# A change to a kernel

A Trainium2 kernel in raw Bass. Each change is traced through the code before it is run; then its result is given, and at the end why.

## The inputs

The reference program's inputs, by name, type and shape:

~~~text
x: float32 [8, 128, 512]
ctx_4096: float32 [8, 128, 512]
pos_BxS2: int32 [8, 128]
mask_BxSxS2_bk0: bool [8, 128, 128]
mask_Bx1x4096_ff1: float32 [8, 1, 512]
mask_BxSxS2_ik0: int32 [8, 128, 128]
L0_xattn_position_bias: float32 [32, 128, 128]
L0_xattn_ln_weight: float32 [512]
L0_xattn_w_q: float32 [4096, 512]
L0_xattn_w_k: float32 [4096, 512]
L0_xattn_w_v: float32 [4096, 512]
L0_xattn_w_out: float32 [512, 4096]
L0_ffn_W_base: float32 [512, 512]
L0_ffn_b_base: float32 [512]
L0_ffn_W_router: float32 [8, 512]
L0_ffn_b_router: float32 [8]
L0_ffn_lora_A: float32 [8, 512, 16]
L0_ffn_lora_B: float32 [8, 16, 512]
L1_xattn_Wq: float32 [64, 128]
L1_xattn_bq: float32 [64]
L1_xattn_Wk: float32 [64, 128]
L1_xattn_bk: float32 [64]
L1_xattn_Wv: float32 [64, 128]
L1_xattn_bv: float32 [64]
L1_xattn_Wo: float32 [128, 64]
L1_xattn_bo: float32 [128]
L1_ffn_weight: int8 [512, 512]
L1_ffn_weight_scales: float16 [512]
L1_ffn_bias: float16 [1, 512]
L2_xattn_Wq: float32 [512, 4096]
L2_xattn_Wk: float32 [512, 1024]
L2_xattn_Wv: float32 [512, 1024]
L2_xattn_Wo: float32 [4096, 512]
L2_ffn_w1: float32 [1376, 512]
L2_ffn_w2: float32 [1376, 512]
L2_ffn_w3: float32 [512, 1376]
L3_xattn_Wq: float32 [512, 4096]
L3_xattn_Wk: float32 [512, 1024]
L3_xattn_Wv: float32 [512, 1024]
L3_xattn_Wo: float32 [4096, 512]
L3_xattn_q_norm_w: float32 [128]
L3_xattn_k_norm_w: float32 [128]
L3_ffn_A_w: float32 [512, 512]
L3_ffn_B_w: float32 [512, 512]
L3_ffn_Wq_w: float32 [16, 512]
L3_ffn_keys: float32 [64, 16]
~~~

## The kernel

This version passes the check below. Parts that the changes do not touch are left out, as marked.

~~~python
import math
from contextlib import ExitStack
import numpy as np
import concourse.bass as bass
from concourse import mybir
F32 = mybir.dt.float32
F32R = mybir.dt.float32r
BF16 = mybir.dt.bfloat16
F16 = mybir.dt.float16
I32 = mybir.dt.int32
I8 = mybir.dt.int8
U8 = mybir.dt.uint8
# ... lines 13 to 15 left out
P = 128
NB = 8
D = 512
DC = D // P
NT = NB * P
BANK = 512
H = 32
HI, LO = 0, 1
# ... lines 24 to 32 left out
class Steps:
    def __init__(self, engine, sem, base=0):
        self.engine, self.sem, self.base, self.n = engine, sem, base, 0
# ... lines 36 to 38 left out
    def wait(self):
        self.engine.wait_ge(self.sem, self.base + self.n)
class Stage:
    def __init__(self, nc, name):
        self.nc, self.name, self.ctx, self.sems = nc, name, ExitStack(), []
# ... lines 44 to 47 left out
    def sb(self, name, shape, dt=F32):
        return self.ctx.enter_context(self.nc.sbuf_tensor(f"{self.name}_{name}", shape, dt))
# ... lines 50 to 55 left out
def mm3(nc, out, lhs, rhs, first=True, last=True):
    for i, (a, b) in enumerate(PASSES):
        ins = nc.tensor.matmul(out, lhs(a), rhs(b), start=first and i == 0, stop=last and i == 2)
    return ins
def load_stage(nc, x, ident, ctx_t, x_in, ident_in, ctxt_in):
    st = Stage(nc, "load")
# ... lines 62 to 64 left out
    with nc.Block() as block:
# ... lines 66 to 77 left out
        def _(dve):
            for c in range(DC):
                dve.wait_ge(hi_done, c + 1)
                nc.vector.tensor_tensor(ctx_t[:, LO, c, :], raw[:, c, :],
                                        ctx_t[:, HI, c, :].bitcast(F32), ALU.subtract).then_inc(lo_done, 1)
            dve.wait_ge(lo_done, DC)
    st.close()
class Norm:
    def __init__(self, st, space):
        space = space[:, 0:11 * NB].rearrange("p (i b) -> p i b", b=NB)
        self.stats = space[:, 0:6, :].rearrange("p i b -> p (i b)").rearrange("p (b i) -> p b i", i=6)
        self.mv = space[:, 6:8, :].rearrange("p i b -> p (i b)").rearrange("p (b i) -> p b i", i=2)
        self.var, self.rstd, self.half = space[:, 8, :], space[:, 9, :], space[:, 10, :]
        self.var_ready, self.rstd_ready = st.sem("var_ready"), st.sem("rstd_ready")
        self.half_set = st.sem("half_set")
# ... lines 93 to 109 left out
class TransposedNorm:
    def __init__(self, nc, st, x, ident, h_t, banks, space, h, lnw_in=None, h2=None, sq=None):
        self.nc, self.x, self.ident, self.h_t, self.lnw_in, self.h, self.h2, self.sq = nc, x, ident, h_t, lnw_in, h, h2, sq
        self.tp = [bank.rearrange("p (c n) -> p c n", c=DC) for bank in banks]
        self.norm = Norm(st, space)
        self.rms = lnw_in is not None
        self.src = h2 if self.rms else h
        self.h_ready, self.tp_ready, self.hi_done, self.lo_done, self.own = (
            st.sem(n) for n in ("h_ready", "tp_ready", "hi_done", "lo_done", "norm_own"))
        if self.rms:
            self.ssq, self.ms, self.r2, self.lnw = (space[:, (i + 11) * NB:(i + 11) * NB + n]
                                                    for i, n in enumerate((NB, NB, NB, DC)))
            self.lnw_loaded, self.ssq_ready, self.ms_ready, self.r2_ready, self.ln_ready = (
                st.sem(n) for n in ("lnw_loaded", "ssq_ready", "rms_ready", "r2_ready", "ln_ready"))
# ... lines 124 to 134 left out
    def on_vector(self, dve):
# ... lines 136 to 154 left out
        for b in range(NB):
# ... lines 156 to 158 left out
            hi = self.h_t[:, HI, :, b * P:(b + 1) * P].bitcast(F32)
# ... lines 160 to 176 left out
    def on_scalar(self, act):
# ... lines 178 to 186 left out
        for b in range(NB):
# ... lines 188 to 190 left out
            if self.rms:
                for c in range(DC):
                    ins = nc.scalar.activation(dst[:, c, :], tile[:, c, :], ACT.Copy, scale=self.lnw[:, c:c + 1])
# ... lines 194 to 196 left out
class Place:
    def __init__(self, g, per, n):
        self.before = g * per + n if n or not isinstance(g, int) else g * per
        self.through = g * per + (n + 1)
        self.slot = n % 2
        self.turn = g * (per // 2) + (n // 2 + 1)
# ... lines 203 to 211 stand in the diff
        self.vcols = self.kvh * P
        self.v_per = BANK // self.vcols
        self.v_tiles = NB * kvb // self.v_per
        self.s_tiles = NB * self.keys // BANK
        self.b_per_s = NB // self.s_tiles
    def q_keys(self, head):
        return [("q", head, 0), ("q", head, 1)]
    def k_keys(self):
        if self.qknorm:
            return [("kt", t) for t in range(4)]
        return [("k", h, half) for h in range(self.kvh) for half in range(2)]
    def v_keys(self):
        return [] if self.qknorm else [("v", t) for t in range(self.v_tiles)]
    def joint_keys(self, ss=()):
        kv, kt = [("kv", n) for n in range(8)], [("kt", t) for t in range(4)]
        return list(ss) + kv[0:4] + kt[0:1] + kv[4:6] + kt[1:2] + kv[6:8] + kt[2:3] + kt[3:4]
    def in_segment(self, j, last):
        return not (last and j + 2 >= self.hpg), not (last and j == self.hpg - 1), not last and j == self.hpg - 1
    def first_a(self):
        order = []
        for head in (0, 1):
            order += self.q_keys(head) + ([("ss", head)] if self.qknorm else [])
        return order + (self.joint_keys() if self.qknorm else self.k_keys() + self.v_keys())
    def segment_a(self, j, last=False):
        q_next, _, kv_next = self.in_segment(j, last)
        q = self.q_keys(j + 2) if q_next else []
        out = [("o", j, b) for b in range(NB)] if (j + 1) % self.out_every == 0 else []
# ... lines 239 to 272 left out
class Share:
    def __init__(self, first, sizes, left, at):
        self.first, self.sizes, self.left, self.at = first, sizes, left, at
        assert sum(map(sum, at.values())) == NF4_STEPS * len(sizes) and left <= sizes[0]
# ... lines 277 to 285 left out
class Rounding:
    SCALE = 2.0 ** 60
    zero = NF4_CODE.index(0.0)
    def __init__(self, nc, st, flat_in, rounded, share, groups):
        code = np.array(NF4_CODE, np.float32)
        bounds = ((code[:-1] + code[1:]) * np.float32(0.5)).astype(np.float32)
        above = np.nextafter(bounds, np.float32(np.inf))
        self.terms = [(float(above[i]), float(code[i])) if i < self.zero else (float(bounds[i]), float(code[i + 1]))
                      for i in range(15)]
        self.nc, self.flat_in, self.rounded, self.groups, self.share = nc, flat_in, rounded, groups, share
        self.sizes, self.per_group = share.sizes, sum(share.sizes)
        cols = self.sizes[0] * NF4_BLOCK
        self.w = st.sb("nf_w", [P, cols])
        self.t = st.sb("nf_t", [P, 2, cols], BF16)
        self.acc = st.sb("nf_acc", [P, cols])
        self.top = st.sb("nf_top", [P, self.sizes[0]])
        self.inv = st.sb("nf_inv", [P, self.sizes[0]])
        self.shifts = st.sb("nf_shifts", [P, 15])
        (self.loaded, self.stored, self.shifts_set, self.own, self.v_ready, self.t_ready, self.t_used, self.done) = (
            st.sem(n) for n in ("nf_loaded", "nf_stored", "nf_shifts_set", "nf_own", "nf_v_ready", "nf_t_ready",
                                "nf_t_used", "nf_done"))
    def piece(self, g, n, last):
        before = sum(self.sizes[:n])
# ... lines 309 to 313 left out
    def set_up_on_vector(self, dve):
        dve.sem_inc(self.t_used, 2)
        dve.sem_inc(self.done, 1)
    def load(self, act, column, blocks):
        cols = blocks * NF4_BLOCK
        act.dma_start(self.w[:, 0:cols], self.flat_in[:, bass.ds(column, cols)]).then_inc(self.loaded, 16)
# ... lines 320 to 323 left out
    def store(self, act, number, column, blocks):
        cols = blocks * NF4_BLOCK
        act.wait_ge(self.done, number + 2)
        act.dma_start(self.rounded[:, bass.ds(column, cols)], self.acc[:, 0:cols]).then_inc(self.stored, 16)
    def on_scalar(self, act, g, last, first, end):
        for step in range(first, end):
            n, i = step // NF4_STEPS, step % NF4_STEPS
            number, column, blocks = self.piece(g, n, last)
            m = g * (15 * len(self.sizes)) + (15 * n + i - 1)
            cols = blocks * NF4_BLOCK
# ... lines 334 to 348 left out
            act.wait_ge(self.t_used, m + 1)
            self.nc.scalar.activation(self.t[:, (15 * n + i - 1) % 2, 0:cols], self.w[:, 0:cols], ACT.Identity,
                                      bias=self.shifts[:, i - 1:i], scale=self.SCALE).then_inc(self.t_ready, 1)
    def on_vector(self, dve, g, last, first, end):
        nc = self.nc
        for step in range(first, end):
            n, i = step // NF4_STEPS, step % NF4_STEPS
            number, _, blocks = self.piece(g, n, last)
            m = g * (15 * len(self.sizes)) + (15 * n + i - 1)
            cols = blocks * NF4_BLOCK
# ... lines 359 to 375 left out
            if i == NF4_STEPS - 1:
                dve.wait_ge(self.t_used, m + 2)
# ... lines 378 to 389 left out
            else:
                dve.wait_ge(self.t_used, m + 2)
                ins = nc.vector.scalar_tensor_tensor(acc, t, c, acc, inner, outer)
            ins.then_inc(self.t_used, 1)
    def finish(self, act):
        act.wait_ge(self.stored, (len(self.sizes) * (self.groups - 1) + 2) * 16)
class SideSteps:
    def __init__(self, emit, engine, g, last):
        self.emit, self.engine, self.g, self.last, self.at = emit, engine, g, last, 0
# ... lines 399 to 403 left out
def attention_stage(nc, plan, x, ident, ctx_t, h_t, pieces_in, mask_in=None, bias_in=None, rope_sb=None, kq_norm_in=None,
                    nf4=None, lnw_in=None):
    st = Stage(nc, plan.name)
    hpg, keys, kvh, kvb = plan.hpg, plan.keys, plan.kvh, plan.kvb
    rope, qknorm = plan.rope, plan.qknorm
# ... lines 409 to 413 left out
    if qknorm:
        wkv = st.sb("wkv", [P, 2, DC, 2, P], F32R)
    else:
        wk = st.sb("wk", [P, kvh, 2, DC, P], F32R)
        wv = st.sb("wv", [P, 2, DC, kvh, P], F32R)
    early = Stage(nc, plan.name + "_norm")
    norm_space = [early.sb("space", [P, 15 * NB]), early.sb("h", [P, NB, D])]
# ... lines 421 to 432 stand in the diff
    inv = st.sb("inv", [P, 2, NB])
    if masked:
        neg = st.sb("neg", [P, NB, P], BF16)
        words = prob[:, 1, :, 0:mask_in.shape[2]].bitcast(I32)
        mask = words if mask_in.shape[2] == P else words.bitcast(U8)
        mask_loaded, s_used = st.sem("mask_loaded"), st.sem("s_used")
# ... lines 439 to 444 left out
    if rope:
        cos, sin = rope_sb
        rot = st.sb("rot", [P, 4, 2, BANK])
        rot_ready, rot_sum, rot_hi, rot_lo = (st.sem(n) for n in ("rot_ready", "rot_sum", "rot_hi", "rot_lo"))
    if qknorm:
        q2 = st.sb("q2", [P, NT])
# ... lines 451 to 457 left out
        half_ = st.sb("half", [P, NB])
        ones = st.sb("ones", [P, 1])
        kqw = st.sb("kqw", [P, 2])
        kw = st.sb("kw", [P, 1])
        kqw_loaded, sq_done, ms_ready, rs_ready, kn_ready = (
            st.sem(n) for n in ("kqw_loaded", "sq_done", "ms_ready", "rs_ready", "kn_ready"))
    pa = st.ps("pa", [P, 2, BANK])
    pscore = st.ps("pscore", [P, 2, BANK])
    ptr = st.ps("ptr", [P, 2, BANK])
    pout = st.ps("pout", [P, 2, BANK])
    raw_loaded = [st.sem("raw_loaded0"), st.sem("raw_loaded1")]
    (split_done, a_ready, a_hi, a_used, s_ready, shift_ready, exp_done, inv_ready, norm_done,
     t_ready, t_hi, t_used, o_ready, o_hi, o_used, own, pool_set, pool_own) = (st.sem(n) for n in (
# ... lines 471 to 480 left out
        steps = SideSteps(rounding.on_scalar if emit_name == "scalar" else rounding.on_vector, engine, g, last)
# ... lines 482 to 488 left out
    class Orders:
        def __init__(self, g=None, last=False):
            first = g is None
            self.a_keys = plan.first_a() if first else plan.a_order(last)
            w_keys = plan.first_w() if first else plan.w_order(last)
            at = 0 if first else g
            def places(keys, first_n, group_n):
                return {k: Place(at, group_n, i + (0 if first else first_n)) for i, k in enumerate(keys)}
            fa, ga = plan.first_a(), plan.a_order()
            self.a = places(self.a_keys, len(fa), len(ga))
            self.hi = places(plan.hi_of(self.a_keys), len(plan.hi_of(fa)), len(plan.hi_of(ga)))
            self.ms = places(plan.ms_of(self.a_keys), len(plan.ms_of(fa)), len(plan.ms_of(ga)))
            self.rot = places(plan.rot_of(self.a_keys), len(plan.rot_of(fa)), len(plan.rot_of(ga)))
            self.w = places(w_keys, n_first_w, n_group_w)
# ... lines 503 to 506 left out
    with nc.Block() as block:
        @block.sync
        def _(sp):
# ... lines 510 to 528 left out
            def group(g, last):
                w = Orders(g, last).w
                for j in range(hpg):
                    for key in plan.segment_w(j, last):
                        load_piece(w[key])
                    if biased and plan.in_segment(j, last)[0]:
                        sp.wait_ge(bias_ready, g * hpg + (j + 1))
# ... lines 536 to 538 left out
        def _(pool):
            def split_piece(key, place, steps):
                src = raw[:, place.slot, :]
# ... lines 542 to 545 left out
                if kind != "o":
                    src = src.rearrange("p (c n) -> p c n", c=DC)
                pool.wait_ge(raw_loaded[place.slot], place.turn * 16)
                pool.sem_inc(piece_seen, 1)
                steps.mark(nc.gpsimd.tensor_scalar(dst(HI), src, 1.0, 0.0, ALU.mult, ALU.add))
                steps.wait()
                nc.gpsimd.tensor_tensor(dst(LO), src, dst(HI).bitcast(F32), ALU.subtract).then_inc(split_done, 1)
# ... lines 553 to 569 left out
            def sum_rotated(key, place):
                tile = key[2] + (2 if key[0] == "k" else 0)
                pool.wait_ge(rot_ready, place.through)
                nc.gpsimd.tensor_tensor(rot[:, tile, 0, :], rot[:, tile, 0, :], rot[:, tile, 1, :],
                                        ALU.add).then_inc(rot_sum, 1)
            def inverse_root(key, place):
                pool.wait_ge(ms_ready, place.through)
                if key[0] == "ss":
                    src, dst = qms[:, key[1] % 2, :], qsc[:, key[1] % 2, :]
                    nc.gpsimd.tensor_tensor(dst, src, half_[:, :], ALU.pow).then_inc(rs_ready, 1)
                else:
                    src, dst = kms[:, key[1], :], krs[:, key[1], :]
                    nc.gpsimd.tensor_tensor(dst, src, half_[:, 0:4], ALU.pow).then_inc(rs_ready, 1)
            norm.on_gpsimd(pool)
            if qknorm:
# ... lines 585 to 587 left out
                nc.gpsimd.tensor_tensor(kw[:, :], kqw[:, 0:1], kqw[:, 1:2], ALU.mult).then_inc(pool_set, 1)
# ... lines 589 to 598 left out
            for key, place in o.w.items():
                if key == ("q", 2):
                    pool.wait_ge(a_ready, o.a["q", 0, 1].through)
# ... lines 602 to 612 left out
            def group(g, last):
                o = Orders(g, last)
                steps = Steps(pool, pool_own, g * n_group_w + n_first_w)
                for j in range(hpg):
# ... lines 617 to 624 left out
                    for n, key in enumerate(pieces + [None]):
# ... lines 626 to 632 left out
                        if key[0] == "o" and plan.out_every == 2 and j % 2 == 0:
                            if j > 0:
                                pool.wait_ge(a_ready, o.a["o", j - 1, NB - 1].through)
                            elif not (isinstance(g, int) and g == 0):
                                pool.wait_ge(a_ready, g * n_group_a + (n_first_a - len(plan.v_keys())))
                        if key[0] == "q" and j > 0:
                            pool.wait_ge(a_ready, o.a["q", j + 1, 1].through)
# ... lines 640 to 652 left out
        def _(pe):
            def tile_of_a(place):
                if place.filled:
                    pe.wait_ge(a_used, place.last_but_one)
# ... lines 657 to 677 left out
            def keys_and_values(o, key):
                out = tile_of_a(o.a[key])
                for i, src in enumerate((ctx_t, h_t)):
                    for c in range(DC):
                        ins = mm3(nc, out[:, i * 2 * P:(i + 1) * 2 * P], lambda p: src[:, p, c, key[1] * P:(key[1] + 1) * P],
# ... lines 683 to 690 left out
            def values(o):
                for key in plan.v_keys():
                    out = tile_of_a(o.a[key])
                    for i in range(plan.v_per):
                        n = key[1] * plan.v_per + i
                        b, src = n // kvb, (ctx_t, h_t)[n % kvb]
                        for c in range(DC):
                            ins = mm3(nc, out[:, i * plan.vcols:(i + 1) * plan.vcols],
                                      lambda p: src[:, p, c, b * P:(b + 1) * P],
                                      lambda p: wv[:, p, c, :, :], c == 0, c == DC - 1)
                    ins.then_inc(a_ready, 1)
            def score_tiles(slot, kv_head, head, tiles):
                for t in tiles:
                    if not (isinstance(head, int) and head * NS + t < 2):
# ... lines 705 to 713 stand in the diff
                flat = prob[:, j % 2, :, :].rearrange("p b k -> p (b k)")
                pe.wait_ge(t_used, head * NS + (t + 1))
                for i in range(4):
                    ins = nc.tensor.transpose(ptr[:, t % 2, i * P:(i + 1) * P],
                                              flat[:, t * BANK + i * P:t * BANK + (i + 1) * P], ident[:, :])
                ins.then_inc(t_ready, 1)
            def weighed(j, head, n):
                col = (j if plan.own_kv else 0) * P
                pe.wait_ge(o_used, head * 2 + (n + 1))
                for t in range(n * NS // 2, (n + 1) * NS // 2):
                    pe.wait_ge(t_used, head * NS + (t + 3))
                    for i in range(bps):
# ... lines 726 to 734 stand in the diff
                for b in batches:
                    out = tile_of_a(o.a["o", j, b])
                    for i in heads:
                        ins = mm3(nc, out, lambda p: ot[:, i % plan.out_every, p, b * P:(b + 1) * P],
                                  lambda p: wo[:, i % 2, p, :], i == heads[0], i == heads[-1])
                    ins.then_inc(a_ready, 1)
            def parts_ready(o, key):
                if rope:
                    pe.wait_ge(rot_lo, o.rot[key].through)
                else:
                    pe.wait_ge(a_used, o.a[key].through)
            norm.on_tensor(pe)
            o = Orders()
            if qknorm:
                pe.wait_ge(pool_set, n_set)
            for head in (0, 1):
                pe.wait_ge(split_done, o.w["q", head].through)
                query_half(o, head, 0)
                query_half(o, head, 1)
                if qknorm:
                    query_squares(o, head, 2 * (head + 1))
            pe.wait_ge(split_done, o.w["k", 0, kvh - 1].through)
            if qknorm:
                pe.wait_ge(split_done, o.w["v", 0, 0].through)
# ... lines 759 to 763 left out
            else:
# ... lines 765 to 767 left out
                pe.wait_ge(split_done, o.w["v", 0, kvh - 1].through)
                values(o)
            def group(g, last):
                o = Orders(g, last)
                for j in range(hpg):
# ... lines 773 to 776 left out
                    kv_head = (j + 1) % hpg if plan.own_kv else 0
# ... lines 778 to 781 left out
                    if j == 0:
                        pe.wait_ge(a_used, g * n_group_a + n_first_a)
                        if rope:
                            pe.wait_ge(rot_lo, g * n_group_rot + n_first_rot)
# ... lines 786 to 789 left out
                    if q_next:
                        pe.wait_ge(split_done, o.w["q", j + 2].through if j else g * n_group_w + n_first_w)
# ... lines 792 to 803 left out
                    else:
                        weighed(j, head, 1)
                        if kv_next:
                            pe.wait_ge(split_done, o.w["k", 1, kvh - 1].through)
# ... lines 808 to 814 left out
                    if qknorm and kv_next:
                        pe.wait_ge(split_done, o.w["v", 1, 0].through)
# ... lines 817 to 828 left out
                    if out_now:
                        pe.wait_ge(split_done, o.w["o", j].through)
# ... lines 831 to 840 left out
                    if kv_next and not qknorm:
                        pe.wait_ge(split_done, o.w["v", 1, kvh - 1].through)
# ... lines 843 to 845 left out
        def _(act):
            def hi(o, key, dst, **scale):
                act.wait_ge(a_ready, o.a[key].through)
                nc.scalar.activation(dst, pa[:, o.a[key].slot, :], ACT.Copy, **scale).then_inc(a_hi, 1)
            def query_hi(o, head, half):
                cols, key = slice(half * BANK, (half + 1) * BANK), ("q", head, half)
# ... lines 852 to 854 left out
                if qknorm:
                    act.wait_ge(a_ready, o.a[key].through)
                    nc.scalar.activation(q2[:, cols], pa[:, o.a[key].slot, :], ACT.Square).then_inc(sq_done, 1)
                hi(o, key, qt[:, head % 2, HI, cols])
            def rotated_hi(o, key, dst):
                tile = key[2] + (2 if key[0] == "k" else 0)
                act.wait_ge(rot_sum, o.rot[key].through)
# ... lines 862 to 868 left out
            def joint_hi(o, key):
# ... lines 870 to 873 left out
                act.wait_ge(a_ready, o.a[key].through)
                src = pa[:, o.a[key].slot, :].rearrange("p (i w n) -> p i w n", i=2, w=2)
                nc.scalar.activation(k2[:, n % 2], src[:, :, 0, :], ACT.Square)
                nc.scalar.activation(kn[:, n // 2 % 2, n % 2 * 2:n % 2 * 2 + 2, :], src[:, :, 0, :], ACT.Copy)
                nc.scalar.activation(v[:, HI, 2 * n:2 * n + 2, :], src[:, :, 1, :], ACT.Copy).then_inc(a_hi, 1)
            def values_hi(o, side=None):
                for key in plan.v_keys():
                    if side:
                        side("values", hpg - 1, len(plan.v_keys()))
                    blocks = slice(key[1] * plan.v_per, (key[1] + 1) * plan.v_per)
                    hi(o, key, v[:, HI, blocks, :].rearrange("p b n -> p (b n)"))
            def exps(slot, head, tiles):
                if masked:
                    act.wait_ge(shift_ready, head + 1)
                for t in tiles:
                    if not masked:
                        act.wait_ge(shift_ready, head * NS + (t + 1))
                    for i in range(bps):
                        b = t * bps + i
                        src, scale = prob[:, slot, b, :], plan.scale
                        if not masked:
                            src, scale = pscore[:, t % 2, i * keys:(i + 1) * keys], qsc[:, slot, b:b + 1]
                        ins = nc.scalar.activation(prob[:, slot, b, :], src, ACT.Exp, bias=shift[:, slot, b:b + 1],
                                                   scale=scale, accum_out=total[:, slot, b:b + 1])
                    if not masked or t == NS - 1:
                        ins.then_inc(exp_done, 1)
            def weight_hi(head, t):
                act.wait_ge(t_ready, head * NS + (t + 1))
                nc.scalar.activation(pt[:, t % 2, HI, :], ptr[:, t % 2, :], ACT.Copy).then_inc(t_hi, 1)
# ... lines 903 to 922 left out
            def group(g, last):
                o = Orders(g, last)
                side = side_steps(act, "scalar", g, last)
                for j in range(hpg):
# ... lines 927 to 956 left out
                    if q_next and (kv_next or not rope):
# ... lines 958 to 961 left out
                    if q_next and rope and not kv_next:
# ... lines 963 to 971 left out
                    if (j + 1) % plan.out_every == 0:
                        for _ in range(4):
                            side("outputs", j, 4)
                    if kv_next:
                        values_hi(o, side)
                if rounding and last:
                    side("rest", 0)
                    rounding.finish(act)
# ... lines 980 to 985 stand in the diff
                if scale is None:
                    nc.vector.tensor_tensor(dst, src, hi_part.bitcast(F32), ALU.subtract).then_inc(a_used, 1)
                else:
                    nc.vector.scalar_tensor_tensor(dst, src, scale, hi_part.bitcast(F32), ALU.mult,
                                                   ALU.subtract).then_inc(a_used, 1)
            def rotate(o, key):
                half = key[2]
                tile, cols = half + (2 if key[0] == "k" else 0), slice(half * BANK, (half + 1) * BANK)
                src = pa[:, o.a[key].slot, :]
                dve.wait_ge(a_ready, o.a[key].through)
                parts = o.rot[key[0], key[1], 0].before
                if not isinstance(parts, int) or parts:
                    dve.wait_ge(rot_lo, parts)
                nc.vector.tensor_tensor(rot[:, tile, 0, :], src, cos[:, cols], ALU.mult)
                nc.vector.tensor_tensor(rot[0:64, tile, 1, :], src[64:128, :], sin[0:64, cols], ALU.mult)
                ins = nc.vector.tensor_tensor(rot[64:128, tile, 1, :], src[0:64, :], sin[64:128, cols], ALU.mult)
                ins.then_inc(rot_ready, 1)
                dve.wait_ge(rot_ready, o.rot[key].through)
                dve.sem_inc(a_used, 1)
# ... lines 1005 to 1020 stand in the diff
                        rotate(o, key)
                for key in plan.k_keys():
# ... lines 1023 to 1040 stand in the diff
                    nc.vector.tensor_scalar(kms[:, t, :], kss[:, t, :], 1.0 / P, 1e-6, ALU.mult, ALU.add).then_inc(ms_ready, 1)
            def norm_keys(o, t):
                dve.wait_ge(rs_ready, o.ms["kn", t].through)
                nc.vector.tensor_tensor(kn[:, t % 2, :, :], kn[:, t % 2, :, :],
                                        krs[:, t, :, None].broadcast_to([P, 4, P]), ALU.mult).then_inc(kn_ready, 1)
            def values_lo(o, side=None):
# ... lines 1047 to 1055 stand in the diff
                        bs = slice(t * bps, (t + 1) * bps)
                        dve.wait_ge(s_ready, head * NS + (t + 1))
                        steps.mark(nc.vector.reduce_max(top[:, slot, bs], pscore[:, t % 2, :].rearrange("p (b k) -> p b k", k=keys), AX.X))
                        steps.wait()
                        nc.vector.scalar_tensor_tensor(shift[:, slot, bs], top[:, slot, bs], -1.0, qsc[:, slot, bs],
                                                       ALU.mult, ALU.mult).then_inc(shift_ready, 1)
# ... lines 1062 to 1064 left out
                for t in range(NS):
                    bs = slice(t * bps, (t + 1) * bps)
                    dve.wait_ge(s_ready, head * NS + (t + 1))
                    add = bias[:, bs, :] if biased else neg[:, bs, :]
                    nc.vector.tensor_tensor(prob[:, slot, bs, :], pscore[:, t % 2, :].rearrange("p (b k) -> p b k", k=keys),
# ... lines 1070 to 1075 left out
                nc.vector.tensor_scalar(shift[:, slot, :], top[:, slot, :], -plan.scale, None, ALU.mult).then_inc(shift_ready, 1)
            def inverse(slot, head, steps, halves=(0, 1)):
                if NS == 4:
                    for half in halves:
                        bs = slice(half * 4, half * 4 + 4)
# ... lines 1081 to 1083 left out
                dve.wait_ge(exp_done, head + 1)
                if not biased:
                    nc.vector.reciprocal(inv[:, slot, :], total[:, slot, :]).then_inc(inv_ready, 1)
                    return
                steps.mark(nc.vector.reciprocal(inv[:, slot, :], total[:, slot, :]))
                steps.wait()
# ... lines 1090 to 1097 stand in the diff
                nc.vector.tensor_tensor(ot[:, j % plan.out_every, LO, cols], pout[:, n, :],
                                        ot[:, j % plan.out_every, HI, cols].bitcast(F32),
                                        ALU.subtract).then_inc(o_used, 1)
            def add_output(o, j, batches):
                for b in batches:
                    dve.wait_ge(a_ready, o.a["o", j, b].through)
                    nc.vector.tensor_tensor(x[:, b, :], pa[:, o.a["o", j, b].slot, :], x[:, b, :],
                                            ALU.add).then_inc(a_used, 1)
            def query_scale(o, head):
                key = ("ss", head)
                dve.wait_ge(a_ready, o.a[key].through)
                nc.vector.tensor_scalar(qms[:, head % 2, :], pa[:, o.a[key].slot, 0:NB], P * 1e-6, None, ALU.add
                                        ).then_inc(ms_ready, 1)
                dve.wait_ge(ms_ready, o.ms[key].through)
                dve.sem_inc(a_used, 1)
            NORMED_AFTER = {("kv", 2): 0, ("kv", 4): 1, ("kv", 6): 2, ("kt", 2): 3}
            norm.on_vector(dve)
            dve.sem_inc(t_used, 2)
            dve.sem_inc(o_used, 2)
            if rounding:
                rounding.set_up_on_vector(dve)
            if masked or qknorm:
# ... lines 1120 to 1142 left out
            def group(g, last):
# ... lines 1144 to 1146 left out
                for j in range(hpg):
# ... lines 1148 to 1155 left out
                    if score_next and qknorm:
                        dve.wait_ge(rs_ready, o.ms["ss", j + 1].through if j else g * n_group_ms + n_first_ms)
# ... lines 1158 to 1209 left out
                    if out_now:
                        dve.wait_ge(a_used, o.a["o", j, 0].before)
# ... lines 1212 to 1233 left out
            dve.wait_ge(a_used, (NG - 1) * n_group_a + n_first_a + len(plan.a_order(True)))
# ... lines 1235 to 1237 left out
def rope_stage(nc, cos, sin, pos_in, iota_in, tables_in):
    st = Stage(nc, "rope")
# ... lines 1240 to 1248 left out
        st.sem(n) for n in ("loaded", "own", "split_done", "hot_ready", "made", "copied"))
    with nc.Block() as block:
# ... lines 1251 to 1258 left out
        def _(dve):
# ... lines 1260 to 1269 left out
            nc.vector.tensor_tensor(pair[:, LO, :, :, :], tab[:, :, :, :], pair[:, HI, :, :, :].bitcast(F32),
                                    ALU.subtract).then_inc(split_done, 1)
# ... lines 1272 to 1294 left out
def ffn0_stage(nc, x, ident, h_t, base_in, side_in, lora_b_in, b_base_in, b_router_in):
    st = Stage(nc, "f0")
# ... lines 1297 to 1324 left out
    with nc.Block() as block:
# ... lines 1326 to 1334 left out
        def _(pool):
# ... lines 1336 to 1342 left out
            nc.gpsimd.tensor_tensor(base[:, LO, :, :], raw[:, :, :], base[:, HI, :, :].bitcast(F32),
                                    ALU.subtract).then_inc(base_split, 1)
# ... lines 1345 to 1380 left out
        def _(dve):
# ... lines 1382 to 1430 left out
            for t in range(2):
                dve.wait_ge(tr_hi, t + 1)
                dst = gated[:, LO, 4 * t:4 * t + 4, :].rearrange("p b n -> p (b n)")
                hi = gated[:, HI, 4 * t:4 * t + 4, :].rearrange("p b n -> p (b n)")
# ... lines 1435 to 1447 left out
    st = Stage(nc, name)
# ... lines 1449 to 1463 left out
def patch_attention_stage(nc, x, h, ident, ctx_in, mask_in, wqk_in, wv_in, wo_in, bqk_in, flag_in, bv_in, bo_in):
    st = Stage(nc, "a1")
# ... lines 1466 to 1495 left out
    ptr = st.ps("ptr", [P, 2, BANK])
# ... lines 1497 to 1509 left out
    def wait(engine, sem, value):
        if not (isinstance(value, int) and value <= 0):
            engine.wait_ge(sem, value)
# ... lines 1513 to 1517 left out
        for slot in range(2):
# ... lines 1519 to 1524 left out
    with nc.Block() as block:
# ... lines 1526 to 1757 left out
        def _(dve):
# ... lines 1759 to 1773 left out
            def keys(b, slot, steps):
# ... lines 1775 to 1863 left out
def ffn1_stage(nc, x, h, ident_bf, weight_in, scales_in, bias_in):
    st = Stage(nc, "f1")
# ... lines 1866 to 1870 left out
    scale = st.sb("scale", [P, NB])
# ... lines 1872 to 1874 left out
    qt = st.sb("qt", [P, 2, DC, P], BF16)
# ... lines 1876 to 1945 left out
def ffn2_stage(nc, x, ident, h_t, rounded):
    st = Stage(nc, "f2")
# ... lines 1948 to 1951 left out
    cols = st.sb("cols", [P, 2, DC, P])
# ... lines 1953 to 1957 left out
    ptr = st.ps("ptr", [P, 2, BANK])
# ... lines 1959 to 1961 left out
    (tr_ready, tr_hi, tr_used, g_ready, silu_done, a_done, g_used, a_hi, a_lo, d_ready, d_used, own) = (
        st.sem(n) for n in ("tr_ready", "tr_hi", "tr_used", "g_ready", "silu_done", "a_done", "g_used",
                            "a_hi", "a_lo", "d_ready", "d_used", "own"))
# ... lines 1965 to 1967 left out
    with nc.Block() as block:
# ... lines 1969 to 1984 left out
        def _(pe):
# ... lines 1986 to 1995 left out
            for n, start in turns:
                pe.wait_ge(loaded[n % 2], (n // 2 + 1) * 48)
                for which in range(3):
# ... lines 1999 to 2001 left out
                    for c in range(DC):
                        src = rows[:, n % 2, which, c * P:(c + 1) * P] if which < 2 else cols[:, n % 2, c, :]
# ... lines 2004 to 2023 left out
        def _(act):
            norm.on_scalar(act)
            for n, start in turns:
                for which in range(3):
# ... lines 2028 to 2033 left out
                    nc.scalar.activation(tr_dst(n, which, HI), ptr[:, k % 2, :], ACT.Copy).then_inc(tr_hi, 1)
                for half in range(2):
# ... lines 2036 to 2043 left out
                    nc.scalar.activation(a[:, n % 2, HI, half * BANK:(half + 1) * BANK], a32[:, half, :],
                                         ACT.Copy).then_inc(a_hi, 1)
        @block.vector
        def _(dve):
# ... lines 2048 to 2055 left out
            for n, start in turns:
# ... lines 2057 to 2069 left out
                for half in range(2):
# ... lines 2071 to 2076 left out
                    dve.sem_inc(g_used, 1)
                    dve.wait_ge(a_hi, k + 1)
                    cols_ = slice(half * BANK, (half + 1) * BANK)
                    nc.vector.tensor_tensor(a[:, n % 2, LO, cols_], a32[:, half, :], a[:, n % 2, HI, cols_].bitcast(F32),
                                            ALU.subtract).then_inc(a_lo, 1)
# ... lines 2082 to 2086 left out
def ffn3_stage(nc, x, ident, h_t, a_in, b_in, router_in, keys_in):
    st = Stage(nc, "f3")
# ... lines 2089 to 2094 left out
    keys = st.sb("keys", [RD3, 2, E3], F32R)
# ... lines 2096 to 2108 left out
    ptr = st.ps("ptr", [P, 2, BANK])
# ... lines 2110 to 2116 left out
    with nc.Block() as block:
# ... lines 2118 to 2125 left out
        def _(pool):
            norm.on_gpsimd(pool)
            for i, (w, loaded, split) in enumerate(((wa, a_loaded, a_split), (wb, b_loaded, b_split))):
# ... lines 2129 to 2131 left out
                nc.gpsimd.tensor_tensor(w[:, LO, :, :], raw[:, i, :, :], w[:, HI, :, :].bitcast(F32),
                                        ALU.subtract).then_inc(split, 1)
# ... lines 2134 to 2192 left out
        def _(dve):
# ... lines 2194 to 2199 left out
            nc.vector.tensor_tensor(router[:, LO, :, :], raw_r[:, :, :], router[:, HI, :, :].bitcast(F32),
                                    ALU.subtract).then_inc(small_split, 1)
            nc.vector.tensor_tensor(keys[:, LO, :], raw_k[:, :], keys[:, HI, :].bitcast(F32), ALU.subtract).then_inc(small_split, 1)
            for half in range(2):
                dve.wait_ge(q_hi, half + 1)
                cols = slice(half * BANK, (half + 1) * BANK)
                nc.vector.tensor_tensor(q[:, LO, cols], pq[0:RD3, :], q[:, HI, cols].bitcast(F32), ALU.subtract).then_inc(q_lo, 1)
# ... lines 2207 to 2224 left out
            dve.sem_inc(shift_ready, 1)
# ... lines 2226 to 2245 left out
            for b in range(NB):
                dve.wait_ge(tr_hi, b + 1)
                nc.vector.tensor_tensor(zt[:, b % 2, LO, :, :].rearrange("p c t -> p (c t)"), ptr[:, b % 2, :],
                                        zt[:, b % 2, HI, :, :].rearrange("p c t -> p (c t)").bitcast(F32),
                                        ALU.subtract).then_inc(tr_used, 1)
# ... lines 2251 to 2256 left out
def store_stage(nc, x, out):
    st = Stage(nc, "store")
    stored = st.sem("stored")
    with nc.Block() as block:
        @block.sync
        def _(sp):
            sp.dma_start(out.rearrange("b t d -> t b d"), x[:, :, :]).then_inc(stored, 16)
            sp.wait_ge(stored, 16)
# ... lines 2265 to 2271 stand in the diff
    out = []
    for key in plan.all_w():
        kind, n = key[0], key[1]
        if kind == "q":
            out.append(columns(wq_t, n % H))
        elif kind == "o":
            out.append(wo_t[n * P:(n + 1) * P, :])
        else:
            out.append(columns(wk_t if kind == "k" else wv_t, n * plan.kvh + key[2]))
# ... lines 2281 to 2288 left out
def program(nc, ins, out):
    rounded = nc.dram_tensor("nf4_rounded", (P, NF4_BLOCKS * NF4_BLOCK), F32, kind="Internal").ap()
    rounded_rows = rounded.rearrange("p n -> (p n)").rearrange("(r c) -> r c", c=D)
    with ExitStack() as ctx:
        def sb(name, shape, dt=F32):
            return ctx.enter_context(nc.sbuf_tensor(name, shape, dt))
        x = sb("x", [P, NB, D])
        ident = sb("ident", [P, P])
        ctx_t = sb("ctx_t", [P, 2, DC, NT], F32R)
        load_stage(nc, x, ident, ctx_t, ins["x"], ins["ident"], ins["ctxt"])
        with nc.sbuf_tensor("h_t0", [P, 2, DC, NT], F32R) as h_t:
# ... lines 2300 to 2317 left out
        with nc.sbuf_tensor("h_t1", [P, 2, DC, NT], F32R) as h_t:
# ... lines 2319 to 2361 left out
    arrays, ins = {}, {}
    for name, a in host_layout({k: np.asarray(v) for k, v in inputs.items()}).items():
        arrays[f"in_{name}"] = np.ascontiguousarray(a)
        ins[name] = nc.dram_tensor(f"in_{name}", a.shape, mybir.dt.from_np(a.dtype), kind="ExternalInput").ap()
# ... lines 2366 to 2368 left out
~~~

## The check

Each version is built for the chip and then run in the instruction-level simulator with its race detector on. The run must end, and the outputs must be finite and agree with the reference within bounds. A version can fail by a data race, a semaphore race, a deadlock, NaN or inf, wrong values, a read of memory that it has not written, or a refusal by the build. The simulator fills memory that was never written with NaN and refuses most reads of bytes that still belong to an earlier tile.

## Change 1, to the kernel above

~~~diff
--- before.py
+++ after.py
@@ -203,9 +203,11 @@
         self.filled = n >= 2 or not isinstance(g, int) or g > 0
         self.last_but_one = g * per + (n - 1) if self.filled else None
 class Plan:
-    def __init__(self, name, hpg, own_kv=False, kvb=1, rope=False, qknorm=False, out_every=2, scale=1.0):
+    def __init__(self, name, hpg, own_kv=False, kvb=1, rope=False, qknorm=False, out_every=2, scale=1.0,
+                 whole_scores=True):
         self.name, self.hpg, self.own_kv, self.kvb = name, hpg, own_kv, kvb
         self.rope, self.qknorm, self.out_every, self.scale = rope, qknorm, out_every, scale
+        self.whole_scores = whole_scores
         self.groups = H // hpg
         self.kvh = hpg if own_kv else 1
         self.keys = kvb * P
@@ -421,12 +423,14 @@
     if lnw_in is not None:
         norm_space += [lnw_in, early.sb("h2", [P, NB, D]), early.sb("sq", [P, 2, D])]
     early.ctx.close()
-    qt = st.sb("qt", [P, 2, 2, NT], F32R)
-    kt = st.sb("kt", [P, kvh, 2, NB * keys], F32R)
-    v = st.sb("v", [P, 2, NB * kvb, plan.vcols], F32R)
+    whole = plan.whole_scores
+    score_parts, score_dt = (1, F32) if whole else (2, F32R)
+    qt = st.sb("qt", [P, 2, score_parts, NT], score_dt)
+    kt = st.sb("kt", [P, kvh, score_parts, NB * keys], score_dt)
+    v = st.sb("v", [P, 1, NB * kvb, plan.vcols])
+    pt = st.sb("pt", [P, 2, 1, BANK])
+    ot = st.sb("ot", [P, plan.out_every, 2, NT], F32R)
     prob = st.sb("prob", [P, 2, NB, keys])
-    pt = st.sb("pt", [P, 2, 2, BANK], F32R)
-    ot = st.sb("ot", [P, plan.out_every, 2, NT], F32R)
     top = st.sb("top", [P, 2, NB])
     shift = st.sb("shift", [P, 2, NB])
     total = st.sb("total", [P, 2, NB])
@@ -705,9 +709,13 @@
                         pe.wait_ge(s_free, head * NS + (t - 1))
                     for i in range(bps):
                         b = t * bps + i
-                        ins = mm3(nc, pscore[:, t % 2, i * keys:(i + 1) * keys],
-                                  lambda p: qt[:, slot, p, b * P:(b + 1) * P],
-                                  lambda p: kt[:, kv_head, p, b * keys:(b + 1) * keys])
+                        out = pscore[:, t % 2, i * keys:(i + 1) * keys]
+                        if whole:
+                            ins = nc.tensor.matmul(out, qt[:, slot, HI, b * P:(b + 1) * P],
+                                                   kt[:, kv_head, HI, b * keys:(b + 1) * keys], start=True, stop=True)
+                        else:
+                            ins = mm3(nc, out, lambda p: qt[:, slot, p, b * P:(b + 1) * P],
+                                      lambda p: kt[:, kv_head, p, b * keys:(b + 1) * keys])
                     ins.then_inc(s_ready, 1)
             def transpose(j, head, t):
                 pe.wait_ge(norm_done, head * 2 + (t * 2 // NS + 1))
@@ -726,9 +734,9 @@
                         b = t * bps + i
                         for s in range(kvb):
                             cols = slice((i * kvb + s) * P, (i * kvb + s + 1) * P)
-                            ins = mm3(nc, pout[:, n, (b % 4) * P:(b % 4 + 1) * P],
-                                      lambda p: v[:, p, b * kvb + s, col:col + P],
-                                      lambda p: pt[:, t % 2, p, cols], s == 0, s == kvb - 1)
+                            ins = nc.tensor.matmul(pout[:, n, (b % 4) * P:(b % 4 + 1) * P],
+                                                   v[:, HI, b * kvb + s, col:col + P], pt[:, t % 2, HI, cols],
+                                                   start=s == 0, stop=s == kvb - 1)
                 ins.then_inc(o_ready, 1)
             def output_tiles(o, j, batches):
                 heads = range(j - plan.out_every + 1, j + 1)
@@ -980,6 +988,9 @@
             body(act, group)
         @block.vector
         def _(dve):
+            def whole_used(o, key):
+                dve.wait_ge(a_hi, o.hi[key].through)
+                dve.sem_inc(a_used, 1)
             def lo(o, key, dst, hi_part, scale=None):
                 dve.wait_ge(a_hi, o.hi[key].through)
                 src = pa[:, o.a[key].slot, :]
@@ -1005,16 +1016,21 @@
             def rotated_lo(o, key, dst, hi_part):
                 tile = key[2] + (2 if key[0] == "k" else 0)
                 dve.wait_ge(rot_hi, o.rot[key].through)
+                if whole:
+                    dve.sem_inc(rot_lo, 1)
+                    return
                 nc.vector.tensor_tensor(dst, rot[:, tile, 0, :], hi_part.bitcast(F32), ALU.subtract).then_inc(rot_lo, 1)
             def query_lo(o, head, half):
                 if rope:
                     rotate(o, ("q", head, half))
+                elif whole:
+                    whole_used(o, ("q", head, half))
                 else:
                     cols = slice(half * BANK, (half + 1) * BANK)
                     lo(o, ("q", head, half), qt[:, head % 2, LO, cols], qt[:, head % 2, HI, cols])
             def rotated_query_lo(o, head, half):
                 cols = slice(half * BANK, (half + 1) * BANK)
-                rotated_lo(o, ("q", head, half), qt[:, head % 2, LO, cols], qt[:, head % 2, HI, cols])
+                rotated_lo(o, ("q", head, half), qt[:, head % 2, score_parts - 1, cols], qt[:, head % 2, HI, cols])
             def keys_lo(o, side=None):
                 if rope:
                     for key in plan.k_keys():
@@ -1023,18 +1039,22 @@
                     if side:
                         side("keys", hpg - 1, len(plan.k_keys()))
                     cols = slice(key[2] * BANK, (key[2] + 1) * BANK)
-                    (rotated_lo if rope else lo)(o, key, kt[:, key[1], LO, cols], kt[:, key[1], HI, cols])
+                    if whole and not rope:
+                        whole_used(o, key)
+                    else:
+                        (rotated_lo if rope else lo)(o, key, kt[:, key[1], score_parts - 1, cols], kt[:, key[1], HI, cols])
             def joint_lo(o, key, steps):
                 n = key[1]
                 if key[0] == "kt":
                     cols = slice(n * BANK, (n + 1) * BANK)
-                    lo(o, key, kt[:, 0, LO, cols], kt[:, 0, HI, cols], kw[:, :])
+                    if whole:
+                        whole_used(o, key)
+                    else:
+                        lo(o, key, kt[:, 0, LO, cols], kt[:, 0, HI, cols], kw[:, :])
                     return
                 dve.wait_ge(a_hi, o.hi[key].through)
                 steps.mark(nc.vector.reduce_sum(kss[:, n // 2, n % 2 * 2:n % 2 * 2 + 2], k2[:, n % 2], AX.X))
-                src = pa[:, o.a[key].slot, :].rearrange("p (i w n) -> p i w n", i=2, w=2)
-                nc.vector.tensor_tensor(v[:, LO, 2 * n:2 * n + 2, :], src[:, :, 1, :],
-                                        v[:, HI, 2 * n:2 * n + 2, :].bitcast(F32), ALU.subtract).then_inc(a_used, 1)
+                dve.sem_inc(a_used, 1)
                 if n % 2 == 1:
                     t = n // 2
                     steps.wait()
@@ -1047,9 +1067,7 @@
                 for key in plan.v_keys():
                     if side:
                         side("values", hpg - 1, len(plan.v_keys()))
-                    blocks = slice(key[1] * plan.v_per, (key[1] + 1) * plan.v_per)
-                    lo(o, key, v[:, LO, blocks, :].rearrange("p b n -> p (b n)"),
-                       v[:, HI, blocks, :].rearrange("p b n -> p (b n)"))
+                    whole_used(o, key)
             def shifts(slot, head, tiles, steps):
                 if not masked:
                     for t in tiles:
@@ -1090,8 +1108,7 @@
                 nc.vector.tensor_tensor(inv[:, slot, :], inv[:, slot, :], valid[:, slot, :], ALU.mult).then_inc(inv_ready, 1)
             def weight_lo(head, t):
                 dve.wait_ge(t_hi, head * NS + (t + 1))
-                nc.vector.tensor_tensor(pt[:, t % 2, LO, :], ptr[:, t % 2, :], pt[:, t % 2, HI, :].bitcast(F32),
-                                        ALU.subtract).then_inc(t_used, 1)
+                dve.sem_inc(t_used, 1)
             def weighed_lo(j, head, n):
                 dve.wait_ge(o_hi, head * 2 + (n + 1))
                 cols = slice(n * BANK, (n + 1) * BANK)
@@ -2265,7 +2282,7 @@
     st.close()
 PLAN0 = Plan("a0", hpg=2, own_kv=True)
 PLAN2 = Plan("a2", hpg=4, rope=True)
-PLAN3 = Plan("a3", hpg=4, kvb=2, qknorm=True)
+PLAN3 = Plan("a3", hpg=4, kvb=2, qknorm=True, whole_scores=False)
 def pieces(plan, wq_t, wk_t, wv_t, wo_t):
     def columns(w, n):
         return w[:, n * P:(n + 1) * P].reshape(DC, P, P).transpose(1, 0, 2).reshape(P, D)
~~~

### Trace

1. The diff, hunk by hunk.
   - `Plan` gains `whole_scores`, True by default. PLAN3 passes False, so a0 and a2 are whole and a3 is not.
   - `qt` and `kt` get one F32 part in a0 and a2, and keep two F32R parts in a3. `v` and `pt` become one-part F32 tensors everywhere. `ot` moves.
   - `score_tiles` uses one fp32 matmul when whole, and `mm3` otherwise.
   - `weighed` uses one fp32 matmul with start/stop flags on `s`.
   - New `whole_used`: wait `a_hi`, then `dve.sem_inc(a_used, 1)`.
   - `rotated_lo` becomes a wait on `rot_hi` and a `sem_inc(rot_lo)` when whole.
   - `query_lo`, `keys_lo`, `joint_lo` for "kt", and `values_lo` call `whole_used` where whole without rope, or for values.
   - `joint_lo` for "kv": the subtraction that carried `.then_inc(a_used, 1)` is replaced by `dve.sem_inc(a_used, 1)`.
   - `weight_lo` becomes a wait on `t_hi` and a `sem_inc(t_used)`.

2. Space. a0, per partition: `qt` goes from 2·2·1024·4 = 16384 B to 8192 B, `kt` (kvh 2) from 16384 to 8192, `v` from 2·8·256·4 = 16384 to 8192, `pt` from 8192 to 4096. Nothing grows, and `v` and `pt` also shrink in a3.

3. Is any missing LO part still indexed? When whole, `rotated_query_lo` and `keys_lo` pass index `score_parts - 1` = 0 and return before using it. In a3 the index is 1, which equals LO. `v[:, LO` and `pt[:, t % 2, LO` have no remaining printed use. Writers of HI are `hi`, `weight_hi` and the third activation in `joint_hi`, each writing part 0 under the same name.

4. Are the matmuls legal and accurate? Both operands are F32 in the whole scores and in `weighed`, and the outputs are 128 or 256 fp32 columns inside a bank. For a3, kvb = 2 gives `start` at s = 0 and `stop` at s = 1. For kvb = 1 both are True. Quarters of a `pout` bank run one after another, each group closed before the next opens. Replacing a three-product split by an fp32 product gives no visible loss of accuracy.

5. `weight_lo`. PE needs `pt` written and `ptr` read before it proceeds past `t_used`. Both are done by the ScalarE copy that raises `t_hi`, and DVE waits for that count before the bare increment. Apart from the opening `sem_inc(t_used, 2)`, all increments of this semaphore are now sequencer increments in program order. The handoff holds.

6. `rotated_lo`, whole. `rot_lo` also releases the `rot` tile for the next `rotate`. The last reader is the ScalarE copy behind `rot_hi`, and `sum_rotated` finished before it. A bare increment after `rot_hi` covers those accesses.

7. What does a bare increment say about earlier DVE work? The Trainium skill's PSUM page states that sequencer-only instructions run once earlier instructions are dispatched, not complete, so an increment there is no completion signal. The kernel's older code respects this: `rotate` has `dve.wait_ge(rot_ready, o.rot[key].through)` before `dve.sem_inc(a_used, 1)`, and `query_scale` waits on `ms_ready` before its increment.

8. `joint_lo` in a3, key ("kv", 0). DVE now executes the wait on `a_hi`, then `steps.mark(nc.vector.reduce_sum(kss[:, 0, 0:2], k2[:, 0], AX.X))`, then `dve.sem_inc(a_used, 1)`. `steps.wait()` sits under `if n % 2 == 1`, so n = 0 has none. The increment can fire while the reduction is still reading `k2[:, 0]`. Before the change the increment hung on the later `tensor_tensor`, whose completion on a strict FIFO engine followed the reduction.

9. Who writes `k2[:, 0]` next? `joint_hi` for ("kv", 2): `nc.scalar.activation(k2[:, n % 2], ..., ACT.Square)`, after `act.wait_ge(a_ready, ...through)`. `first_a` in a3 has 6 tiles before kv0 (two query halves and "ss" for each of two heads), so kv0 is n = 6 and kv2 is n = 8. PE fills kv2 after `a_used >= last_but_one` = 7, which is met by the increments through kv0. The chain is: kv0's bare increment, PE's matmuls for kv2, `a_ready`, ScalarE's Square into `k2[:, 0]`. No link contains completion of kv0's reduction.

10. Does kv1 close it? `joint_lo(kv1)` marks its reduction, increments `a_used` to 8, and only then reaches `steps.wait()`. PE needs 7 for kv2, so it does not need kv1's release at all. The wait orders DVE's own later read of `kss`. Nothing printed joins it to ScalarE's kv2 Square. Lines 870 to 873 of `joint_hi` are left out, and a wait there on a DVE count could close this; none is visible.

11. Middle and last trips. kv1 against kv3 uses `k2[:, 1]`: PE needs 8 for kv3, met by kv1's bare increment, which precedes the `steps.wait()`. kv4 against kv6 has kv5 and kt1 between; kv6 needs `a_used` through kv5, whose increment again precedes its wait. In-order completion does not help, since kv5's increment requires only dispatch. The exposure recurs in each group that reloads keys.

12. `a_used` now mixes completion increments and bare ones. In a3, kt0 keeps `lo`, whose `scalar_tensor_tensor` increments on completion. Then kv4 waits `a_hi`, issues a reduction and increments bare. PE's wait for kv5 (through kt0) could be met by kv4's increment instead of kt0's, with kt0's PSUM read pending. This is a semaphore ambiguity, met after kv0 to kv3.

13. Same question in a0: `add_output` increments on completion and `values_lo` follows with `whole_used`, judging by the ScalarE and PE order. Tile v0's bare increment could stand in for output 7's. The DVE lines between, 1212 to 1233, are left out, and an own-completion wait there may close it. This stays possible, not shown.

14. Weighing. The shapes, dtypes and space hold. The firmest fault is the release of kv tiles in a3 before the reduction of `k2` is complete, leaving the VectorE read and ScalarE's overwrite unordered. It needs no unusual timing for a race detector to see it. The counting ambiguity on `a_used` is second; it would come earlier in a0 only if the unseen lines leave it open. The forecast is a data race, with doubt from the unseen lines of `joint_hi`.

Verdict before the run: it fails with a data race (chance of passing: 32 in 100).

### Result

The version failed with a data race.

~~~text
RaceCondition: Single-core race (core 0)
WRITE(a3_q2) without proper synchronization with prior op READ(a3_q2) which is DVE instruction #2902, but this WRITE is only synchronized with DVE instructions through #2901.
Prior Instruction I-13754 : DVE TensorReduce wait:S[a3_a_hi]>=5 out=[dt.float32@a3_kss_set:[[16, 128], [1, 2]]] in=[dt.float32@a3_q2_set:[[1024, 128], [128, 2], [1, 128]]] op=AluOpType.add axis=AxisListType.X  update:S[a3_own]++1
Current Instruction I-13243 : ACT Activation wait:S[a3_a_ready]>=9 out=[dt.float32@a3_q2_set:[[1024, 128], [1, 256]]] in=[dt.float32@a3_pa_set:[[1024, 128], [256, 2], [1, 128]], 0, 1, 0] func=ActivationFunctionType.Square 
~~~

## Trying a fix

Steps 8 and 9 found this fault. DVE #2902, the `a3_kss` reduction waiting for `a3_a_hi` >= 5, is kv0's. The Activation at `a3_a_ready` >= 9 is kv2's Square into `a3_q2`, evidently the storage of `k2`. The release must follow `steps.wait()`, for odd and even keys alike.

~~~diff
--- before.py
+++ after.py
@@ -1055,8 +1055,8 @@
                 dve.wait_ge(a_hi, o.hi[key].through)
                 steps.mark(nc.vector.reduce_sum(kss[:, n // 2, n % 2 * 2:n % 2 * 2 + 2], k2[:, n % 2], AX.X))
+                steps.wait()
                 dve.sem_inc(a_used, 1)
                 if n % 2 == 1:
                     t = n // 2
-                    steps.wait()
                     nc.vector.tensor_scalar(kms[:, t, :], kss[:, t, :], 1.0 / P, 1e-6, ALU.mult, ALU.add).then_inc(ms_ready, 1)
             def norm_keys(o, t):
~~~

`steps.wait()` now holds `dve.sem_inc(a_used, 1)` until the marked reduction is complete, so PE, `a_ready` and ScalarE's Square follow the read. The same wait orders kv4's increment after kt0's subtraction, which completes earlier on the engine. The reduction depends on nothing after the wait, and no count or space total changes, so a deadlock is unlikely. The remaining risk is a fault later in a3 that this race hid, perhaps in the left-out lines. Chance of passing: 83 in 100.

The patched version passed the check.

The run confirms that waiting for the reduction before the release passes the check; the patched version was not run on a chip. It cures the `k2` fault and undoes no part of the change. For every kv key, odd or even, the release of the `pa` tile now comes after the reduction is complete. The run does not prove `whole_used` in a0, whose bare increment may follow `add_output`; a wait there rests on left-out lines.

## Why change 1 failed

The deciding rule is in the Trainium skill's PSUM page: a sequencer-only instruction waits for earlier instructions to be dispatched, not completed. Before the change the later subtraction into `v[:, LO` carried the increment, and on the in-order VectorE queue its completion also stood for the reduction's.

On a chip the order is equally unguaranteed. Whether the overwrite would strike is open, since PE must run 24 matmul passes for kv2 first (not run).

The trace in hindsight. Steps 7 to 9 decided it, and their counts hold. Step 3's list of the writers of HI is incomplete: under rope, in a2, `rotated_hi` copies the rotated queries and keys to its `dst`, though this does not touch the fault. Step 4 is false in "the outputs are 128 or 256 fp32 columns" for the new fp32 matmuls: whole plans have kvb = 1, so both outputs are 128; 256 occurs only in a3's `mm3`. Step 10's doubt about left-out lines is settled: no wait there protects the pair. Step 11 holds for kv1 against kv3, but its case of kv4 against kv6 is not shown. `NORMED_AFTER` pairs kv4 with `norm_keys` for tile 1, whose `kn_ready` comes on completion and, if it is issued after kv4's reduction, stands for that reduction too. If PE waits for it before kt1, which the left-out lines would show, kv6 is ordered after kv4's read. Step 12's ambiguity is absent from the patched version: the reduction wait precedes kv4's increment, and in-order VectorE work puts kt0's subtraction before it. Step 13 rested on left-out lines; that a0 code is unchanged in the patched version, so the check reported nothing there, while the chip question stays open.

To carry over. When a compute instruction that carried a release is replaced by a bare sequencer increment, list every earlier instruction on that engine whose reads or writes it also released, and check that each is waited for before the increment or reaches the consumer through another completion.
